# A change to a kernel

A Trainium2 kernel in raw Bass. Each change is traced through the code before it is run; then its result is given, and at the end why.

## The inputs

The reference program's inputs, by name, type and shape:

~~~text
x: float32 [8, 512, 512]
ctx_1024: float32 [8, 512, 512]
L0_attn_Wq: float32 [512, 512]
L0_attn_bq: float32 [512]
L0_attn_Wk: float32 [512, 512]
L0_attn_bk: float32 [512]
L0_attn_Wv: float32 [512, 512]
L0_attn_bv: float32 [512]
L0_attn_dist_emb: float32 [1023, 32]
L0_attn_Wo: float32 [512, 512]
L0_attn_bo: float32 [512]
L0_attn_ln_gamma: float32 [512]
L0_attn_ln_beta: float32 [512]
L0_xattn_Wq: float32 [16, 512, 64]
L0_xattn_bq: float32 [16, 64]
L0_xattn_Wk: float32 [16, 512, 64]
L0_xattn_bk: float32 [16, 64]
L0_xattn_Wv: float32 [16, 512, 64]
L0_xattn_bv: float32 [16, 64]
L0_xattn_Wo: float32 [1024, 512]
L0_xattn_bo: float32 [512]
L0_ffn_slot_query: float32 [1, 16, 512]
L0_ffn_d_Wq: float32 [512, 512]
L0_ffn_d_Wk: float32 [512, 512]
L0_ffn_d_Wv: float32 [512, 512]
L0_ffn_d_Wo: float32 [512, 512]
L0_ffn_d_bq: float32 [512]
L0_ffn_d_bk: float32 [512]
L0_ffn_d_bv: float32 [512]
L0_ffn_d_bo: float32 [512]
L0_ffn_c_Wq: float32 [512, 512]
L0_ffn_c_Wk: float32 [512, 512]
L0_ffn_c_Wv: float32 [512, 512]
L0_ffn_c_Wo: float32 [512, 512]
L0_ffn_c_bq: float32 [512]
L0_ffn_c_bk: float32 [512]
L0_ffn_c_bv: float32 [512]
L0_ffn_c_bo: float32 [512]
L0_ffn_e_ln_g: float32 [16, 512]
L0_ffn_e_ln_b: float32 [16, 512]
L0_ffn_e_W1: float32 [16, 512, 2048]
L0_ffn_e_b1: float32 [16, 2048]
L0_ffn_e_Wg: float32 [16, 512, 2048]
L0_ffn_e_bg: float32 [16, 2048]
L0_ffn_e_W2: float32 [16, 2048, 512]
L0_ffn_e_b2: float32 [16, 512]
~~~

## The kernel

This version passes the check below. Parts that the changes do not touch are left out, as marked.

~~~python
import concourse.bass as bass
from concourse import mybir
from contextlib import ExitStack
F32 = mybir.dt.float32
F32R = mybir.dt.float32r
ALU = mybir.AluOpType
ACT = mybir.ActivationFunctionType
AX = mybir.AxisListType
B, S, E = 8, 512, 512
P = 128
T4 = S // P
K4 = E // P
H = 16
D = E // H
HQ = P // D
# ... lines 16 to 31 left out
WIN = 640
SCALE_A = float(D) ** -0.5
BIG = 3.0e38
def self_attention(nc, dr, sem):
    with ExitStack() as ctx:
        def sb(name, shape, dt=F32):
            return ctx.enter_context(nc.sbuf_tensor(name, shape, dt))
        def ps(name, shape):
            return ctx.enter_context(nc.psum_tensor(name, shape, F32))
        xT = sb("a_xT", [P, K4, S])
        wq, wk, wv = (sb(f"a_w{n}", [P, K4, E]) for n in "qkv")
        cols = sb("a_cols", [P, H // HQ, 3])
# ... lines 44 to 62 left out
        bk = sb("a_bk", [P, XP])
        ps_b = ps("a_ps_b", [P, 3 * 512])
        ps_q, ps_k = ps_b[:, 128:128 + WIN], ps_b[:, 128 + WIN:128 + 2 * WIN]
# ... lines 66 to 68 left out
        ps_c = ps("a_ps_c", [P, 512])
# ... lines 70 to 72 left out
        def inside(g):
            return not isinstance(g, int) or 0 <= g < QUADS
        def steps(e, quad):
            for g in (-2, -1, 0):
                quad(g, g % 4)
            with e.Fori(1, QUADS - 7, 8) as g:
# ... lines 79 to 87 left out
        def _(sp):
            def settle():
                sp.sem_inc(sem["a_sp_waited"], 1)
            def write(g, j, h):
                for kind, st in (("q", stage_q), ("k", stage_k)):
                    sp.wait_ge(sem[f"a_{kind}_staged"], NT * g + T4 * h + T4)
                    settle()
# ... lines 95 to 100 left out
            def read(g, j, h):
                sp.wait_ge(sem[f"a_k_written{h % 2}"], 16 * (2 * g + h // 2 + 1))
                settle()
                free = NT * g + T4 * (h - 3)
                if counts(free):
                    sp.wait_ge(sem["a_summed"], free)
                    settle()
                sp.dma_start(rk[h][:, :, :], sheared("k", j, T4 * h, T4)).then_inc(sem[f"a_rk{h}"], 16)
                for half in range(2):
                    if half == 0:
                        sp.wait_ge(sem[f"a_q_written{h % 2}"], 16 * (2 * g + h // 2 + 1))
                        settle()
                    free = NT * g + T4 * (h - 2) + 2 * half + 2
                    if not (isinstance(g, int) and g == 0 and h < 2):
                        sp.wait_ge(sem["a_summed"], free)
                        settle()
                    n = 2 * (h % 2) + half
                    sp.dma_start(rq[n][:, :, :], sheared("q", j, T4 * h + 2 * half, 2)).then_inc(sem[f"a_rq{n}"], 16)
            def store(g, j):
                sp.wait_ge(sem["a_cx_out"], 2 * g + 2)
                settle()
                sp.dma_start(dr["a_ctxT"](g), v[(j + 3) % 4][:, :]).then_inc(sem["a_stored"], 16)
            def store_kv(g, n):
                sp.wait_ge(sem["a_kv_out"], 4 * g + n + 1)
                settle()
                sp.dma_start(dr[("b_k", "b_v")[n % 2]](2 * g + n // 2), kv[n % 2][:, :])\
                    .then_inc(sem[f"a_kv_stored{n % 2}"], 16)
            def quad(g, j):
                for h in range(HQ):
# ... lines 130 to 137 left out
                    if h == 0 and inside(g - 1):
                        store(g - 1, (j - 1) % 4)
            sp.sem_inc(sem["a_stored"], 16)
            for k in range(K4):
                sp.dma_start(xT[:, k, :], dr["xT"](0)[:, k, :]).then_inc(sem[f"a_x_in{k}"], 16)
                sp.dma_start(wq[:, k, :], dr["a_wq"][:, k, :]).then_inc(sem["a_wq_in"], 16)
            sp.dma_start(cols[:, :, :], dr["a_cols"]).then_inc(sem["a_cols_in"], 16)
# ... lines 145 to 160 left out
        def _(pe):
# ... lines 162 to 174 left out
            def turn(g, i):
                n = NT * g + i
                pe.wait_ge(sem["a_normed"], n + 1)
                if counts(n):
                    pe.wait_ge(sem["a_pt_out"], n)
                for r in range(T4):
                    mm = pe.transpose(ps_t[:, r * P:(r + 1) * P], sc[i % SC][:, r * P:(r + 1) * P], ident[:, :])
                mm.then_inc(sem["a_turned"], 1)
            def bands(g, j, i):
# ... lines 184 to 191 left out
                pe.matmul(ps_q[:, 0:384], qs[j % 2][:, h, rows], eq[:, w:w + 384], start=True, stop=True)
                if counts(free):
                    pe.wait_ge(sem["a_k_staged"], free)
                pe.matmul(ps_q[:, 384:WIN], qs[j % 2][:, h, rows], eq[:, w + 384:w + WIN], start=True, stop=True)
# ... lines 196 to 199 left out
            def project_qk(g, j, which, k):
# ... lines 201 to 211 left out
                mm = pe.matmul(ps_c[:, :], (wq, wk)[which][:, k, j * P:(j + 1) * P], xT[:, k, :],
# ... lines 213 to 215 left out
            def project_v(g, j, t):
                if t == 0:
                    pe.wait_ge(sem["a_lo"], 2 * g + 2)
                for k in range(K4):
                    mm = pe.matmul(ps_c[:, t * P:(t + 1) * P], xT[:, k, t * P:(t + 1) * P], wv[:, k, j * P:(j + 1) * P],
# ... lines 221 to 223 left out
            def context(g, j, half):
                pe.wait_ge(sem["a_pt_out"], NT * g + HALF * (half + 1))
                pe.wait_ge(sem["a_v_out"], g + 1)
                if half == 0 and inside(g + 2):
                    pe.wait_ge(sem["a_lo"], 2 * (g + 2) + 1)
                elif half == 0:
                    pe.wait_ge(sem["a_cx_out"], 2 * g)
                elif inside(g + 2):
                    pe.wait_ge(sem["a_v_out"], g + 3)
                else:
                    pe.wait_ge(sem["a_cx_out"], 2 * g + 1)
                for n in range(2):
                    for late in range(2):
                        for hh in range(2):
                            r, h, row = 2 * late + n, 2 * half + hh, D * (2 * late + hh)
                            mm = pe.matmul(ps_c[row:row + D, :], v[j][:, r * P + D * h:r * P + D * (h + 1)],
                                           pt[:, hh, r, :], start=(n == 0), stop=(n == 1))
                mm.then_inc(sem["a_cx_ready"], 1)
# ... lines 242 to 257 left out
            def quad(g, j):
                for i in range(NT):
# ... lines 260 to 272 left out
                    if i == CX_AT[1] and inside(g - 1):
                        context(g - 1, (j - 1) % 4, 1)
                    if i == CX_AT[0] and inside(g):
                        context(g, j, 0)
# ... lines 277 to 280 left out
                    if i >= LAG_A and inside(g):
                        turn(g, i - LAG_A)
                    elif i < LAG_A and inside(g - 1):
                        turn(g - 1, NT + i - LAG_A)
# ... lines 285 to 291 left out
        def _(act):
            def softexp(g, i):
                n = i % SC
                act.wait_ge(sem["a_summed"], NT * g + i + 1)
                act.activation(sc[n][:, :], sc[n][:, :], ACT.Exp, bias=mx[:, n:n + 1], scale=-1.0,
                               accum_out=sm[:, n:n + 1]).then_inc(sem["a_exped"], 1)
            def stage(g, j, i):
                h, t = i // T4, i % T4
                for kind, src, st in (("q", ps_q, stage_q), ("k", ps_k, stage_k)):
# ... lines 301 to 305 left out
            def high(g, j, which):
# ... lines 307 to 310 left out
                act.activation(hi["qk"[which]][:, :], ps_c[:, :], ACT.Identity, bias=cols[:, j, which:which + 1])\
                   .then_inc(sem["a_hi"], 1)
            def load_x(g):
                act.wait_ge(sem["a_v_ready"], g)
                for k in range(K4):
                    act.dma_start(xT[:, k, :], dr["xT"](g)[:, k, :]).then_inc(sem[f"a_x_in{k}"], 16)
            def kv_out(g, j, n):
# ... lines 318 to 320 left out
                if n % 2 == 0:
                    act.activation(kv[n % 2][:, :], ps_o[:, :], ACT.Identity, bias=bk[:, 2 * j + n // 2:2 * j + n // 2 + 1])\
# ... lines 323 to 330 left out
            def quad(g, j):
                for i in range(NT):
# ... lines 333 to 339 left out
                    if i in HI_AT and inside(g + 2):
                        high(g + 2, (j + 2) % 4, HI_AT.index(i))
                    if i == LOAD_AT and j == 2 and inside(g + 2) and not (isinstance(g, int) and g < 0):
                        load_x(g + 2)
# ... lines 344 to 352 left out
        def _(dve):
            def tables():
# ... lines 355 to 357 left out
                for i, dst in enumerate((eq, ek)):
                    x, rest, part = tab[i], tab[2 + i], rk[i][:, 0:2, :].rearrange("p a b -> p (a b)")
                    mask = emask[:, i:i + 1]
# ... lines 361 to 364 left out
                    dve.tensor_scalar(x, top.bitcast(F32), mask, None, ALU.mult).then_inc(sem["a_tab"], 1)
                    dve.wait_ge(sem["a_tab"], n + 3)
                    dve.tensor_scalar(part, rest, mask, None, ALU.mult).then_inc(sem["a_tab"], 1)
# ... lines 368 to 372 left out
            def low(g, j, which):
# ... lines 374 to 378 left out
                dve.scalar_tensor_tensor(lo[n][:, :], ps_c[:, :], cols[:, j, which:which + 1], hi[n][:, :].bitcast(F32),
                                         ALU.add, ALU.subtract).then_inc(sem["a_lo"], 1)
            def stack(g, j, n):
                h, part = STACKS[n]
                if n == 0:
                    dve.wait_ge(sem["a_lo"], 2 * g + 2)
                free = NT * (g - 2) + T4 * h + T4
                if part == 0 and counts(free):
                    dve.wait_ge(sem["a_score"], free)
                dst, kind, block = ((qs, "q", 1), (qs, "q", 3), (ks, "k", 2), (ks, "k", 3))[part]
                dve.tensor_copy(dst[j % 2][D * block:D * block + D, h, :], lo[kind][D * h:D * h + D, :].bitcast(F32))\
                   .then_inc(sem["a_lo_stacked"], 1)
            def v_out(g, j):
# ... lines 392 to 394 left out
                dve.tensor_copy(v[j][:, :], ps_c[:, :]).then_inc(sem["a_v_out"], 1)
# ... lines 396 to 420 left out
            def cx_out(g, j, half):
                rows, others = slice(64 * half, 64 * half + 64), slice(64 - 64 * half, 128 - 64 * half)
                moved = v[(j + 3) % 4]
                dve.wait_ge(sem["a_cx_ready"], 2 * g + half + 1)
                dve.tensor_copy(moved[rows, :], ps_c[others, :]).then_inc(sem["a_cx_moved"], 1)
                dve.wait_ge(sem["a_cx_moved"], 2 * g + half + 1)
                dve.scalar_tensor_tensor(moved[rows, :], ps_c[rows, :], cols[rows, j, 2:3], moved[rows, :],
                                         ALU.add, ALU.add).then_inc(sem["a_cx_out"], 1)
            def quad(g, j):
                for i in range(NT):
# ... lines 431 to 440 left out
                    if i == CX_OUT_AT[1] and inside(g - 1):
                        cx_out(g - 1, (j - 1) % 4, 1)
                    if i == CX_OUT_AT[0] and inside(g):
                        cx_out(g, j, 0)
                    if i == V_OUT_AT and inside(g + 1):
                        v_out(g + 1, (j + 1) % 4)
                    if i in HI_AT and inside(g + 2):
                        low(g + 2, (j + 2) % 4, HI_AT.index(i))
                    for n in range(NT):
                        late = (STACK_TICKS[n] - i) // NT
                        if STACK_TICKS[n] == i + NT * late and inside(g + 2 - late):
                            stack(g + 2 - late, (j + 2 - late) % 4, n)
# ... lines 453 to 456 left out
        def _(pool):
# ... lines 458 to 463 left out
            def stack(g, j, n, normed):
                h, part = STACKS[n]
                if counts(normed):
                    pool.wait_ge(sem["a_normed"], normed)
                    pool.sem_inc(sem["a_pool_waited"], 1)
                if n == 0:
                    pool.wait_ge(sem["a_hi"], 2 * g + 2)
                    pool.sem_inc(sem["a_pool_waited"], 1)
                free = NT * (g - 2) + T4 * h + T4
                if part == 0 and counts(free):
                    pool.wait_ge(sem["a_score"], free)
                    pool.sem_inc(sem["a_pool_waited"], 1)
                dst, kind, block = ((qs, "q", 0), (qs, "q", 2), (ks, "k", 0), (ks, "k", 1))[part]
                pool.tensor_copy(dst[j % 2][D * block:D * block + D, h, :], hi[kind][D * h:D * h + D, :].bitcast(F32))\
                    .then_inc(sem["a_hi_stacked"], 1)
                pool.wait_ge(sem["a_hi_stacked"], NT * g + n + 1)
                pool.sem_inc(sem["a_pool_waited"], 1)
            def quad(g, j):
                for i in range(NT):
# ... lines 483 to 486 left out
                    for n in range(NT):
                        late = (STACK_TICKS[n] - i) // NT
                        if STACK_TICKS[n] == i + NT * late and inside(g + 2 - late):
                            stack(g + 2 - late, (j + 2 - late) % 4, n, NT * g + i)
            steps(pool, quad)
A_SEMS = ["a_" + n for n in ["dve_waited", "pool_waited", "sp_waited", "wq_in", "wk_in", "wv_in", "cols_in", "tables_in",
                             "ident_in", "hi_stacked", "lo_stacked", "q_staged", "k_staged", "cx_out",
# ... lines 494 to 500 left out
def project_norm(nc, dr, sem, z, chunks, affine):
    with ExitStack() as ctx:
        def sb(name, shape, dt=F32):
            return ctx.enter_context(nc.sbuf_tensor(z + name, shape, dt))
# ... lines 505 to 526 left out
        def steps(e, step):
            for s in range(R):
                step(s, s)
            with e.Fori(R, UNITS - R, R) as s:
# ... lines 531 to 536 left out
        def early(s, n):
            return isinstance(s, int) and s < n
        block = ctx.enter_context(nc.Block())
        @block.sync
        def _(sp):
            def settle():
                sp.sem_inc(sem[z + "sp_waited"], 1)
            def load(u, j):
                if not early(u, R):
                    sp.wait_ge(sem[z + "projected"], u - R + 1)
                    settle()
                    sp.wait_ge(sem[z + "biased"], u - R + 1)
                    settle()
                sp.dma_start(cT[j][:, :, :], dr[z + "cT"](u)).then_inc(sem[f"{z}in{j}"], 16)
                sp.dma_start(x[j][:, :], dr[z + "x"](u)).then_inc(sem[f"{z}in{j}"], 16)
            def store(u, j):
                sp.wait_ge(sem[z + "y"], u + 1)
                settle()
                sp.dma_start(dr[z + "y"](u), y[j][:, :]).then_inc(sem[f"{z}stored{j}"], 16)
                sp.wait_ge(sem[z + "yT"], u + 1)
                settle()
                sp.dma_start(dr[z + "yT"](u), yT[j][:, :, :]).then_inc(sem[f"{z}stored{j}"], 16)
            def step(s, j):
                if has(s, 0):
                    load(s, j)
                if has(s, R - 1):
                    store(s - (R - 1), (j + 1) % R)
# ... lines 564 to 576 left out
        def _(pe):
# ... lines 578 to 584 left out
            def turn(u, j):
                pe.wait_ge(sem[z + "y"], u + 1)
                if not early(u, 2):
                    pe.wait_ge(sem[z + "yT"], u - 1)
                for k in range(K4):
                    mm = pe.transpose(ps_y[j % 2][:, k * P:(k + 1) * P], y[j][:, k * P:(k + 1) * P], ident[:, :])
                mm.then_inc(sem[z + "turned"], 1)
            def step(s, j):
                if has(s, 0):
                    project(s, j)
                if has(s, TURN):
                    turn(s - TURN, (j - TURN) % R)
# ... lines 597 to 667 left out
        def _(act):
            def std(u, j, r):
                act.wait_ge(sem[f"{z}var{r}"], u + 1)
                act.activation(st[j][:, r, 8:9], st[j][:, r, 7:8], ACT.Sqrt, bias=eps[:, r:r + 1])\
                   .then_inc(sem[f"{z}std{r}"], 1)
            def norm(u, j, r):
# ... lines 674 to 677 left out
                act.activation(dst[:, :], h[j][:, :], ACT.Identity, bias=st[j][:, r, 10:11],
# ... lines 679 to 685 left out
                    std(s - SHIFT, (j - SHIFT) % R, 1)
                if has(s, SCALES1):
                    norm(s - SCALES1, (j - SCALES1) % R, 1)
            act.wait_ge(sem[z + "eps"], 2)
            steps(act, step)
def norm_sems(z):
    return [z + n for n in ["sp_waited", "pool_waited", "dve_waited", "const_in", "projected", "biased", "biased_h", "y", "yT",
                            "summed", "turned", "shifted", "scaled", "normed", "eps", "bn0", "bn1",
                            "var0", "var1", "std0", "std1", "inv0", "inv1", "scales0", "scales1"]
            + [f"in{j}" for j in range(8)] + [f"stored{j}" for j in range(8)]]
KD = 64
XH = 16
XW = XH * KD
PAIRS = B * (XH // 2)
NP = 2 * T4
XP = XH // 2
SCALE_B = float(KD) ** -0.5
def cross_attention(nc, dr, sem):
    with ExitStack() as ctx:
        def sb(name, shape, dt=F32):
            return ctx.enter_context(nc.sbuf_tensor(name, shape, dt))
# ... lines 707 to 714 stand in the diff
        sc = [[sb(f"b_sc{j}{i}", [P, S]) for i in range(NP)] for j in range(2)]
        mx, sm, inv = ([sb(f"b_{n}{j}", [P, NP]) for j in range(2)] for n in ("mx", "sm", "inv"))
        pt = sb("b_pt", [P, 2, T4, S])
        cx = [sb(f"b_cx{i}", [P, S]) for i in range(2)]
        mask = sb("b_mask", [P, S])
        ident = sb("b_ident", [P, P])
        ps_s = [ps(f"b_ps_s{i}", [P, 512]) for i in range(4)]
        ps_t = [ps(f"b_ps_t{i}", [P, 512]) for i in range(2)]
        ps_q = ps("b_ps_q", [P, 512])
        ps_c = ps("b_ps_c", [P, 512])
        def width(i):
            return (i // 2 + 1) * P
# ... lines 727 to 737 stand in the diff
            return isinstance(n, int) and n < k
        block = ctx.enter_context(nc.Block())
        @block.sync
# ... lines 741 to 757 stand in the diff
                    settle()
                sp.dma_start(kT[j % 2][:, :], dr["b_k"](n)).then_inc(sem[f"b_k_in{j % 2}"], 16)
            def load_v(n, j):
                if not early(n, 2):
                    sp.wait_ge(sem["b_cx_ready"], n - 1)
                    settle()
                sp.dma_start(v[j % 2][:, :, :].rearrange("p t n -> p (t n)"), dr["b_v"](n))\
                    .then_inc(sem[f"b_v_in{j % 2}"], 16)
            def store(n, j):
                sp.wait_ge(sem["b_cx_out"], n + 1)
# ... lines 768 to 801 stand in the diff
                if i == 0:
                    pe.wait_ge(sem["b_q_out"], n + 1)
                    pe.wait_ge(sem[f"b_k_in{j % 2}"], (n - j % 2) * 8 + 16)
                if not (early(n, 1) and i == 0):
                    pe.wait_ge(sem["b_summed"], NP * n + i)
                for t in (i // 2, i // 2 + 1):
                    for h in range(2):
                        r = slice(KD * h, KD * (h + 1))
                        pe.matmul(ps_s[t % 2 * 2 + h][:, 0:width(2 * t)], qT[j % 2][r, t * P:(t + 1) * P],
                                  kT[j % 2][r, 0:width(2 * t)], start=True, stop=True).then_inc(sem["b_score"], 1)
            def turn(n, j, i):
                pe.wait_ge(sem["b_normed"], NP * n + i + 1)
                if not (early(n, 1) and i < 2):
                    pe.wait_ge(sem["b_pt_out"], NP * n + i - 1)
                for r in range(i // 2 + 1):
                    mm = pe.transpose(ps_t[i % 2][:, r * P:(r + 1) * P], sc[j % 2][i][:, r * P:(r + 1) * P], ident[:, :])
                mm.then_inc(sem["b_turned"], 1)
            def context(n, j):
                pe.wait_ge(sem["b_pt_out"], NP * n + NP)
                pe.wait_ge(sem[f"b_v_in{j % 2}"], (n - j % 2) * 8 + 16)
                if not early(n, 1):
                    pe.wait_ge(sem["b_cx_out"], n)
                for r in range(T4):
                    for h in range(2):
                        mm = pe.matmul(ps_c[KD * h:KD * (h + 1), r * P:S], v[j % 2][:, r, KD * h:KD * (h + 1)],
                                       pt[:, h, r, r * P:S], start=(r == 0), stop=(r == T4 - 1))
                mm.then_inc(sem["b_cx_ready"], 1)
            def pair(n, j):
                for i in range(NP):
# ... lines 831 to 844 stand in the diff
            def q_out(n, j):
# ... lines 846 to 852 stand in the diff
                               bias=mx[j % 2][:, i:i + 1], scale=-1.0,
                               accum_out=sm[j % 2][:, i:i + 1]).then_inc(sem["b_exped"], 1)
            def cx_out(n, j):
# ... lines 856 to 874 stand in the diff
                c = S - width(i)
                dve.wait_ge(sem["b_score"], NP * n + i + 1)
                if not early(n, 2):
                    dve.wait_ge(sem["b_turned"], NP * (n - 2) + i + 1)
                dve.sem_inc(sem["b_dve_waited"], 1)
                dve.tensor_tensor_reduce(out=sc[j % 2][i][:, 0:width(i)], in0=ps_s[i % 4][:, 0:width(i)],
                                         in1=mask[:, c:S], scale=-SCALE_B, scalar=BIG, op0=ALU.add, op1=ALU.min,
                                         accum_out=mx[j % 2][:, i:i + 1]).then_inc(sem["b_summed"], 1)
            def invert(n, j, i):
                dve.wait_ge(sem["b_exped"], NP * n + i + 1)
                dve.reciprocal(inv[j % 2][:, i:i + 1], sm[j % 2][:, i:i + 1]).then_inc(sem["b_inverse"], 1)
            def pt_out(n, i):
                h, t = i % 2, i // 2
                dve.wait_ge(sem["b_turned"], NP * n + i + 1)
                if i == 0 and not early(n, 1):
                    dve.wait_ge(sem["b_cx_ready"], n)
                dve.tensor_copy(pt[:, h, 0:t + 1, t * P:(t + 1) * P],
                                ps_t[i % 2][:, 0:width(i)].rearrange("p (r n) -> p r n", n=P))\
                   .then_inc(sem["b_pt_out"], 1)
            def pair(n, j):
                for half in (0, 4):
                    if inside(n):
                        for i in range(half, half + 4):
                            add_max(n, j, i)
                    for i in range(half, half + 4):
                        if not early(n, 1):
                            pt_out(n - 1, i)
# ... lines 902 to 908 stand in the diff
            def norm(n, j, i):
                pool.wait_ge(sem["b_inverse"], NP * n + i + 1)
                pool.sem_inc(sem["b_pool_waited"], 1)
                pool.tensor_scalar(sc[j % 2][i][:, 0:width(i)], sc[j % 2][i][:, 0:width(i)], inv[j % 2][:, i:i + 1],
                                   None, ALU.mult).then_inc(sem["b_normed"], 1)
            with pool.Fori(0, PAIRS, 2) as n:
                for j in range(2):
# ... lines 916 to 922 stand in the diff
HS = H * NS
SB = NS * B
SCALE_F = float(D) ** -0.5
def loop(e, n, step, lag):
    for s in range(2):
        step(s, s)
    with e.Fori(2, n - 2, 2) as s:
        for j in range(2):
            step(s + j, j)
    for s in range(n - 2, n + lag):
        step(s, s % 2)
def inside(s, lag, n):
    return not isinstance(s, int) or 0 <= s - lag < n
def early(s, n):
    return isinstance(s, int) and s < n
def norm_and_slots(nc, dr, sem, first):
    with ExitStack() as ctx:
        def sb(name, shape, dt=F32):
            return ctx.enter_context(nc.sbuf_tensor("f_" + name, shape, dt))
        def ps(name, shape):
            return ctx.enter_context(nc.psum_tensor("f_" + name, shape, F32))
# ... lines 944 to 952 left out
        bias = sb("bias", [P, E])
# ... lines 954 to 962 left out
        cols = sb("cols", [P, 3, K4])
# ... lines 964 to 968 left out
        wq, wkT = (mixed[:, 2 * i:2 * i + 2, :, :].rearrange("p b k n -> p (b k n)").rearrange("p (k n) -> p k n", k=K4)
                   for i in range(2))
        o, h = x[0], x[1]
        cx = x[2][:, :].rearrange("p (k n) -> p k n", k=K4)
# ... lines 973 to 981 left out
        def _(sp):
            def settle():
                sp.sem_inc(sem["f_sp_waited"], 1)
            def load(u):
                if u >= CT:
                    sp.wait_ge(sem["f_projected"], u - CT + 1)
                    settle()
                if u >= R:
                    sp.wait_ge(sem["f_y"], u - R + 1)
                    settle()
                sp.dma_start(cT[u % CT][:, :, :], dr["nb_cT"](u)).then_inc(sem[f"f_in{u % R}"], 16)
                sp.dma_start(x[u % R][:, :], dr["nb_x"](u)).then_inc(sem[f"f_in{u % R}"], 16)
            def store(b):
                sp.wait_ge(sem["f_y"], T4 * b + T4)
                settle()
                sp.dma_start(dr["x2_out"](b), y[b % 2][:, :, :]).then_inc(sem[f"f_stored{b % 2}"], 16)
                sp.wait_ge(sem["f_yT"], T4 * b + T4)
                settle()
                sp.dma_start(dr["x2T_out"](b), yT[b % 2][:, :, :]).then_inc(sem[f"f_stored{b % 2}"], 16)
# ... lines 1001 to 1003 left out
            sp.dma_start(bias[:, :], dr["nb_bo"]).then_inc(sem["f_bias_in"], 16)
# ... lines 1005 to 1007 left out
            for tile, n in ((wq, "d_wq"), (sqT[:, :, :], "sqT"), (cols[:, :, :], "d_cols"), (wkT, "d_wkT")):
                sp.dma_start(tile, dr[n]).then_inc(sem["f_setup_in"], 16)
            for u in range(CT, UNITS):
# ... lines 1011 to 1019 left out
                if u == UNITS // 2 + 6:
                    sp.dma_start(first["bias"][:, :, :, :], dr["e_bias"]).then_inc(sem["d_const_in"], 16)
                if u % T4 == 2 and u >= 2 * T4:
                    store((u - 2 * T4) // T4)
            for b in range(B - 2, B):
                store(b)
            sp.wait_ge(sem["f_o"], 2)
            settle()
# ... lines 1028 to 1032 left out
        def _(pe):
# ... lines 1034 to 1040 left out
            def turn(u):
                pe.wait_ge(sem["f_y"], u + 1)
                if u:
                    pe.wait_ge(sem["f_yT"], u)
                for k in range(K4):
                    mm = pe.transpose(ps_y[:, k * P:(k + 1) * P], y[u // T4 % 2][:, u % T4, k * P:(k + 1) * P], ident[:, :])
                mm.then_inc(sem["f_turned"], 1)
            def queries():
                pe.wait_ge(sem["f_setup_in"], 64)
                for m in range(K4):
                    for k in range(K4):
                        mm = pe.matmul(ps_m[:, 0, m * NS:(m + 1) * NS], wq[:, k, m * P:(m + 1) * P], sqT[:, k, :],
                                       start=(k == 0), stop=(k == K4 - 1))
                mm.then_inc(sem["f_q_ready"], 1)
            def folded():
                pe.wait_ge(sem["f_qd"], 1 + K4 * HQ)
                for m in range(K4):
                    mm = pe.matmul(ps_m[64 * (m % 2):64 * (m % 2) + 64, 1, m // 2:m // 2 + 1],
                                   qd[:, m, :, :].rearrange("p h s -> p (h s)"), cols[:, 1, m:m + 1],
# ... lines 1060 to 1097 left out
            for s in range(STEPS):
# ... lines 1099 to 1106 left out
                if 0 <= s - 2 < UNITS:
                    turn(s - 2)
# ... lines 1109 to 1125 left out
            for m in range(K4):
                mm = pe.matmul(ps_s[:, 1, :], cx[:, m, :], wo[:, m, :], start=(m == 0), stop=(m == K4 - 1))
# ... lines 1128 to 1133 left out
        def _(pool):
            pool.wait_ge(sem["f_bias_in"], 16)
            for u in range(UNITS):
                pool.wait_ge(sem[f"f_in{u % R}"], 32 * (u // R) + 32)
                pool.sem_inc(sem["f_pool_waited"], 1)
                pool.tensor_tensor(x[u % R][:, :], x[u % R][:, :], bias[:, :], ALU.add).then_inc(sem["f_biased"], 1)
        @block.vector
        def _(dve):
# ... lines 1142 to 1171 left out
            def spread():
# ... lines 1173 to 1175 left out
                for m in range(K4):
                    for hh in range(HQ):
                        r = slice(D * hh, D * (hh + 1))
                        dve.tensor_scalar(qd[r, m, hh, :], ps_m[r, 0, m * NS:(m + 1) * NS], cols[r, 0, m:m + 1], None,
# ... lines 1180 to 1230 left out
            for m in range(K4):
                ins = dve.tensor_scalar(cx[:, m, :], ps_s[:, 0, m * SB:(m + 1) * SB], cols[:, 2, m:m + 1], None, ALU.add)
# ... lines 1233 to 1249 left out
        def _(act):
            def std(u):
                act.wait_ge(sem["f_var"], u + 1)
                act.activation(st[u % R][:, 8:9], st[u % R][:, 7:8], ACT.Sqrt, bias=eps[:, :]).then_inc(sem["f_std"], 1)
            def norm(u):
# ... lines 1255 to 1259 left out
                act.activation(y[b % 2][:, t, :], x[u % R][:, :], ACT.Identity, bias=st[u % R][:, 10:11],
                               scale=st[u % R][:, 9:10]).then_inc(sem["f_y"], 1)
            def softexp(b):
                j = b % 2
                for i in range(2):
                    act.wait_ge(sem["f_max"], 2 * b + i + 1)
                    act.activation(sc[j][:, i, :], sc[j][:, i, :], ACT.Exp, bias=sm[j][:, i, 0:1], scale=-1.0,
# ... lines 1267 to 1285 left out
            act.activation(ns[:, 8:9], ns[:, 7:8], ACT.Sqrt, bias=eps[:, :]).then_inc(sem["f_o_std"], 1)
F_SEMS = ["f_" + n for n in ["sp_waited", "pool_waited", "dve_waited", "const_in", "bias_in", "setup_in", "end_in",
                             "projected", "biased", "summed", "bn", "var", "std", "inv", "scales", "y", "turned", "yT",
                             "q_ready", "qd", "cb_ready", "cb", "a_ready", "a", "scored", "scaled", "max", "exped",
                             "sum_inv", "probs", "probs_turned", "pt", "mixed", "mixed_out", "cx_ready", "cx", "o_ready",
# ... lines 1291 to 1295 left out
def experts(nc, dr, sem, first):
    with ExitStack() as ctx:
        def sb(name, shape, dt=F32):
            return ctx.enter_context(nc.sbuf_tensor("d_" + name, shape, dt))
# ... lines 1300 to 1304 left out
        hT, bias, ident = first["hT"], first["bias"], first["ident"]
# ... lines 1306 to 1316 left out
        def _(sp):
            def settle():
                sp.sem_inc(sem["d_sp_waited"], 1)
            def step(e, j):
                if not early(e, 2):
                    sp.wait_ge(sem["d_wide"], 2 * e - 3)
                    settle()
                if not early(e, 1):
                    sp.dma_start(w1[j][:, :, :], dr["w1"](e)).then_inc(sem[f"d_w1_in{j}"], 16)
                if not early(e, 2):
                    sp.wait_ge(sem["d_wide"], 2 * e - 2)
                    settle()
                if not early(e, 1):
                    sp.dma_start(wg[j][:, :, :], dr["wg"](e)).then_inc(sem[f"d_wg_in{j}"], 16)
                if not early(e, 2):
                    sp.wait_ge(sem["d_narrow"], e - 1)
                    settle()
# ... lines 1334 to 1365 left out
        def _(dve):
            def step(e, j):
# ... lines 1368 to 1374 left out
                for i in range(2):
                    dve.wait_ge(sem["d_turned"], 2 * e + i + 1)
                    dve.tensor_tensor(act_in[:, i, :, :],
                                      ps_t[:, i, :].rearrange("p (n r) -> p n r", r=32)[:, :, 0:B],
                                      bias[:, e, i, :].unsqueeze(2).to_broadcast([P, FC, B]), ALU.add)\
# ... lines 1380 to 1423 left out
def slots_to_tokens(nc, dr, sem):
    with ExitStack() as ctx:
        def sb(name, shape, dt=F32):
            return ctx.enter_context(nc.sbuf_tensor("e_" + name, shape, dt))
# ... lines 1428 to 1430 left out
        cols = sb("cols", [P, 3, K4])
# ... lines 1432 to 1440 left out
        xT = [sb(f"xT{i}", [P, K4, S]) for i in range(2)]
# ... lines 1442 to 1454 left out
        def _(sp):
            def settle():
                sp.sem_inc(sem["e_sp_waited"], 1)
            def load(b, j):
                if not early(b, 2):
                    sp.wait_ge(sem["e_scored"], b - 1)
                    settle()
                    sp.wait_ge(sem["e_xb"], b - 1)
                    settle()
                sp.dma_start(xT[j][:, :, :], dr["x2T"](b)).then_inc(sem[f"e_in{j}"], 16)
                sp.dma_start(x[j][:, :, :], dr["x2"](b)).then_inc(sem[f"e_in{j}"], 16)
            def store(b, j):
                sp.wait_ge(sem["e_normed"], b + 1)
                settle()
                sp.dma_start(dr["out"](b), h[j][:, :, :]).then_inc(sem[f"e_stored{j}"], 16)
            def step(s, j):
                if inside(s, -1, B):
                    load(s + 1, 1 - j)
                if inside(s, 1, B):
                    store(s - 1, 1 - j)
            for j in range(2):
                sp.sem_inc(sem[f"e_stored{j}"], 16)
            for tile, n in ((o[:, :], "o1"), (y[:, :], "y_all"), (b2[:, :], "e_b2"), (ident[:, :], "ident"),
                            (wk[:, :, :], "c_wk"), (wv[:, :, :], "c_wv"), (cols[:, :, :], "c_cols"),
# ... lines 1479 to 1487 left out
        def _(pe):
# ... lines 1489 to 1522 left out
            def scores(b, j):
# ... lines 1524 to 1526 left out
                for t in range(T4):
                    for k in range(K4):
                        mm = pe.matmul(ps_s[:, t // 2, (t % 2) * HS:(t % 2 + 1) * HS], xT[j][:, k, t * P:(t + 1) * P],
# ... lines 1530 to 1532 left out
            def turn(b, j):
                pe.wait_ge(sem["e_probs"], b + 1)
                if not early(b, 1):
                    pe.wait_ge(sem["e_pt"], b)
                for i in range(2):
                    for t in range(T4):
                        mm = pe.transpose(ps_t[:, i, t * P:(t + 1) * P], sc[j][:, t, i * P:(i + 1) * P], ident[:, :])
                mm.then_inc(sem["e_turned"], 1)
# ... lines 1541 to 1549 left out
            def step(s, j):
                if inside(s, 0, B):
                    scores(s, j)
                if inside(s, 1, B):
                    turn(s - 1, 1 - j)
# ... lines 1555 to 1572 left out
        def _(dve):
# ... lines 1574 to 1580 left out
            for m in range(K4):
                dve.tensor_copy(bq[:, m, :], cols[:, 0, m:m + 1].to_broadcast([P, P])).then_inc(sem["e_bq"], 1)
# ... lines 1583 to 1585 left out
            for i, dst in enumerate((kd, vd)):
                dve.wait_ge(sem["e_kv_ready"], i + 1)
                for m in range(K4):
                    for hh in range(HQ):
                        r = slice(D * hh, D * (hh + 1))
                        dve.tensor_scalar(dst[r, m, :, hh, :],
                                          ps_s[r, i, m * SB:(m + 1) * SB].rearrange("p (s b) -> p b s", b=B),
                                          cols[r, 1 + i, m:m + 1], None, ALU.add).then_inc(sem["e_kd"], 1)
# ... lines 1594 to 1665 left out
        def _(act):
            fold_out(act, 1, lambda d, s: act.activation(d, s, ACT.Copy))
            def step(s, j):
# ... lines 1669 to 1677 left out
                if inside(s, 1, B):
                    act.wait_ge(sem["e_var"], b + 1)
                    act.activation(st[i][:, :, 8:9], st[i][:, :, 7:8], ACT.Sqrt, bias=eps[:, :])\
                       .then_inc(sem["e_std"], 1)
                    act.wait_ge(sem["e_scales"], b + 1)
                    for t in range(T4):
                        ins = act.activation(h[i][:, t, :], h[i][:, t, :], ACT.Identity, bias=st[i][:, t, 10:11],
# ... lines 1685 to 1710 left out
        "c_bo": bc("c_bo"), "out": lambda b: out[b].rearrange("(t p) e -> p t e", p=P),
    }
def attention_views(nc, t, x1T):
    chunks = lambda ap: ap.rearrange("(k p) n -> p k n", p=P)
    group = lambda n, per: (lambda q: chunks(t[n][q % per]))
    batch = lambda ap, per: (lambda q: chunks(ap[q // per]))
    scratch = lambda name, shape: nc.dram_tensor(name, shape, F32).ap()
    col = lambda ap: (lambda u: ap[u // T4].rearrange("(k p) (t n) -> t p k n", p=P, n=P)[u % T4])
    tok = lambda ap: (lambda u: ap.rearrange("b (t p) e -> (b t) p e", p=P)[u])
    bc = lambda ap: ap.partition_broadcast(P)
    ctx1, ctx2 = scratch("ctx1", (QUADS, P, S)), scratch("ctx2", (PAIRS, P, S))
    kv2 = [scratch(n, (PAIRS, P, S)) for n in ("k2", "v2")]
    x1, x2, x2T = (scratch(n, (B, S, E)) for n in ("x1", "x2", "x2T"))
    whole = lambda ap: ap.rearrange("(b m) p s -> b (m p) s", b=B)
    dr = {
        "ident": t["ident"], "emask": t["emask"], "dist_rev": t["dist_rev"], "dist_fwd": t["dist_fwd"],
        "xT": batch(t["xT"], QUADS // B), "a_cols": t["a_cols"],
        "a_band_q": scratch("band_q", (2, HQ, P, T4, WIN)),
        "a_band_k": scratch("band_k", (2, HQ, P, T4, WIN)), "a_ctxT": lambda q: ctx1[q],
        "a_oc": batch(t["ctxT"], QUADS // B), "b_wkv": lambda i: t["b_wkv"][i], "b_bk": t["b_bk"],
        "b_k": lambda q: kv2[0][q], "b_v": lambda q: kv2[1][q],
# ... lines 1732 to 1738 stand in the diff
        "x2T_out": lambda b: x2T[b].rearrange("(k p) s -> p k s", p=P),
    }
    for n in "qkv":
        dr["a_w" + n] = chunks(t["a_w" + n])
    dr["b_wq"] = lambda q: t["b_wq"][q % (PAIRS // B)]
    return dr, x2, x2T
def program(nc, t, out):
    shared = {}
    def run(phase, names, *more, last=()):
        sems = {n: nc.alloc_semaphore(n) for n in names}
        phase(nc, dr, {**sems, **shared}, *more)
        sems.update({n: shared.pop(n) for n in last})
        nc.clear_and_free_semaphores(list(sems.values()))
        nc.all_engine_barrier()
    x1T = nc.dram_tensor("x1T", (B, E, S), F32).ap()
    dr, x2, x2T = attention_views(nc, t, x1T)
    dr.update(ffn_views(nc, t, x2, x2T, out))
    run(self_attention, A_SEMS)
    run(project_norm, norm_sems("na_"), "na_", K4, True)
    run(cross_attention, B_SEMS)
    with ExitStack() as ctx:
        def sb(name, shape):
            return ctx.enter_context(nc.sbuf_tensor("d_" + name, shape, F32))
        first = {"w1": sb("w10", [P, K4, F]), "wg": sb("wg0", [P, K4, F]), "hT": sb("hT", [P, K4, SB + 24]),
                 "bias": sb("bias", [P, NS, 2, FC]), "ident": sb("ident", [P, P])}
        shared.update({n: nc.alloc_semaphore(n) for n in FIRST_SEMS})
        run(norm_and_slots, F_SEMS, first)
        run(experts, D_SEMS, first, last=FIRST_SEMS)
    run(slots_to_tokens, E_SEMS)
def kernel(**inputs):
    import numpy as np
    import concourse.bacc as _bacc
    from concourse.bass_utils import run_bass_kernel_spmd as _run
    nc = _bacc.Bacc("TRN2", target_bir_lowering=False, num_devices=1, dynamic_dma_scratch_size=2048)
    a = {}
    c = np.ascontiguousarray
    i = {k: np.asarray(v) for k, v in inputs.items()}
    a["x"] = i["x"]
    a["xT"] = c(i["x"].transpose(0, 2, 1))
    a["ctxT"] = c(i["ctx_1024"].transpose(0, 2, 1))
    for n in "qkv":
        a[f"a_w{n}"] = i[f"L0_attn_W{n}"]
    a["a_cols"] = c(np.stack([i[f"L0_attn_b{n}"].reshape(-1, P) for n in "qkv"]).transpose(2, 1, 0))
    w = {n: i[f"L0_xattn_W{n}"].reshape(-1, 2, K4, P, KD).transpose(0, 3, 2, 1, 4).reshape(-1, P, K4 * P) for n in "qkv"}
# ... lines 1783 to 1789 stand in the diff
    for n, rows in (("dist_fwd", table), ("dist_rev", table[::-1])):
        d = np.zeros((1024, D), np.float32)
        d[:1023] = rows
        a[n] = c(np.tile(d.T, (4, 1)))
    block = np.arange(P) // D
    a["emask"] = c(np.stack([block < 2, block % 2 == 0], axis=1).astype(np.float32))
    a["ident"] = np.eye(P, dtype=np.float32)
    mask = np.zeros((P, S), np.float32)
    mask[:, S - P:] = np.where(np.tril(np.ones((P, P), bool)), 0.0, -1e30)
    a["mask"] = mask
    for n in ("d_Wq", "d_Wv", "d_Wo", "c_Wk", "c_Wv", "c_Wo"):
        a[n] = i["L0_ffn_" + n]
    for n in ("d_Wk", "c_Wq"):
        a[n + "T"] = c(i["L0_ffn_" + n].T)
    for z in "dc":
        a[z + "_cols"] = c(np.stack([i[f"L0_ffn_{z}_b{n}"].reshape(4, P) for n in "qkv"]).transpose(2, 0, 1))
        a[z + "_bo"] = i[f"L0_ffn_{z}_bo"]
    a["slots"] = c(i["L0_ffn_slot_query"][0])
    a["sqT"] = c(i["L0_ffn_slot_query"][0].T)
    for n in ("e_ln_g", "e_ln_b", "e_b2", "e_W1", "e_Wg", "e_W2"):
        a[n] = i["L0_ffn_" + n]
    a["e_bias"] = c(np.stack([i["L0_ffn_e_b1"], i["L0_ffn_e_bg"]], axis=1)
                    .reshape(NS, 2, FQ, 4, P).transpose(4, 0, 1, 3, 2).reshape(P, NS, 2, FC))
# ... lines 1813 to 1817 left out
~~~

## The check

Each version is built for the chip and then run in the instruction-level simulator with its race detector on. The run must end, and the outputs must be finite and agree with the reference within bounds. A version can fail by a data race, a semaphore race, a deadlock, NaN or inf, wrong values, a read of memory that it has not written, or a refusal by the build. The simulator fills memory that was never written with NaN and refuses most reads of bytes that still belong to an earlier tile.

## Change 1, to the kernel above

~~~diff
--- before.py
+++ after.py
@@ -707,8 +707,8 @@
         def ps(name, shape):
             return ctx.enter_context(nc.psum_tensor(name, shape, F32))
         xT = [sb(f"b_xT{i}", [P, K4, S]) for i in range(2)]
-        wq = [sb(f"b_wq{i}", [P, K4, P]) for i in range(2)]
-        cols = [sb(f"b_cols{i}", [P, 2]) for i in range(4)]
+        wq = sb("b_wq", [P, XP, K4, P])
+        cols = sb("b_cols", [P, XP, 2])
         qT = [sb(f"b_qT{i}", [P, S]) for i in range(2)]
         kT = [sb(f"b_kT{i}", [P, S]) for i in range(2)]
         v = [sb(f"b_v{i}", [P, T4, P]) for i in range(2)]
@@ -727,11 +727,11 @@
         def steps(e, pair):
             for n in range(4):
                 pair(n, n)
-            with e.Fori(4, PAIRS - 12, 8) as n:
-                for j in range(8):
-                    pair(n + j, j % 4)
-            for n in range(PAIRS - 12, PAIRS + 1):
-                pair(n, n % 4)
+            with e.Fori(4, PAIRS - 28, 16) as n:
+                for j in range(16):
+                    pair(n + j, (4 + j) % 16)
+            for n in range(PAIRS - 28, PAIRS + 1):
+                pair(n, n % 16)
         def inside(n):
             return not isinstance(n, int) or 0 <= n < PAIRS
         def early(n, k):
@@ -741,17 +741,11 @@
         def _(sp):
             def settle():
                 sp.sem_inc(sem["b_sp_waited"], 1)
-            def load_q(n, j):
-                if not early(n, 2):
-                    sp.wait_ge(sem["b_q_ready"], n - 1)
+            def load_x(n, j):
+                if not early(n, 16):
+                    sp.wait_ge(sem["b_q_ready"], n - 8)
                     settle()
-                s = sem[f"b_in{j % 2}"]
-                sp.dma_start(wq[j % 2][:, :, :].rearrange("p k n -> p (k n)"), dr["b_wq"](n)).then_inc(s, 16)
-                sp.dma_start(xT[j % 2][:, :, :], dr["x1T"](n)).then_inc(s, 16)
-                if not early(n, 4):
-                    sp.wait_ge(sem["b_cx_out"], n - 3)
-                    settle()
-                sp.dma_start(cols[j][:, :], dr["b_cols"](n)).then_inc(s, 16)
+                sp.dma_start(xT[j // XP][:, :, :], dr["x1T"](n)).then_inc(sem[f"b_in{j // XP}"], 16)
             def load_k(n, j):
                 if not early(n, 2):
                     sp.wait_ge(sem["b_score"], NP * (n - 1))
@@ -768,34 +762,37 @@
                 settle()
                 sp.dma_start(dr["b_cxT"](n), cx[j % 2][:, :]).then_inc(sem[f"b_stored{j % 2}"], 16)
             def pair(n, j):
+                if j % XP == 0 and inside(n + XP):
+                    load_x(n + XP, (j + XP) % 16)
+                if not early(n, 2):
+                    store(n - 2, (j - 2) % 16)
                 if inside(n + 2):
-                    load_q(n + 2, (j + 2) % 4)
-                if not early(n, 2):
-                    store(n - 2, (j - 2) % 4)
-                if inside(n + 2):
-                    load_k(n + 2, (j + 2) % 4)
+                    load_k(n + 2, (j + 2) % 16)
                 if inside(n + 1) and not early(n, 1):
-                    load_v(n + 1, (j + 1) % 4)
-            load_q(0, 0)
+                    load_v(n + 1, (j + 1) % 16)
+            load_x(0, 0)
+            sp.dma_start(wq[:, 0, :, :].rearrange("p k n -> p (k n)"), dr["b_wq"](0)).then_inc(sem["b_wq_in0"], 16)
+            sp.dma_start(cols[:, :, :], dr["b_cols"]).then_inc(sem["b_const_in"], 16)
             load_k(0, 0)
             sp.dma_start(ident[:, :], dr["ident"]).then_inc(sem["b_const_in"], 16)
             sp.dma_start(mask[:, :], dr["mask"]).then_inc(sem["b_const_in"], 16)
-            load_q(1, 1)
             load_k(1, 1)
+            for m in range(1, XP):
+                sp.dma_start(wq[:, m, :, :].rearrange("p k n -> p (k n)"), dr["b_wq"](m)).then_inc(sem["b_wq_in"], 16)
             load_v(0, 0)
             load_v(1, 1)
             steps(sp, pair)
-            store(PAIRS - 1, (PAIRS - 1) % 4)
+            store(PAIRS - 1, (PAIRS - 1) % 16)
             for i in range(2):
                 sp.wait_ge(sem[f"b_stored{i}"], 16 * (PAIRS // 2))
         @block.tensor
         def _(pe):
             def project_q(n, j, k):
                 if k == 0:
-                    pe.wait_ge(sem[f"b_in{j % 2}"], (n - j % 2) * 24 + 48)
+                    pe.wait_ge(sem[f"b_in{j // XP}"], n - j + 16)
                     if not early(n, 1):
                         pe.wait_ge(sem["b_q_out"], n)
-                mm = pe.matmul(ps_q[:, :], wq[j % 2][:, k, :], xT[j % 2][:, k, :], start=(k == 0), stop=(k == K4 - 1))
+                mm = pe.matmul(ps_q[:, :], wq[:, j % XP, k, :], xT[j // XP][:, k, :], start=(k == 0), stop=(k == K4 - 1))
                 if k == K4 - 1:
                     mm.then_inc(sem["b_q_ready"], 1)
             def scores(n, j, i):
@@ -831,14 +828,16 @@
                     if i in (0, 4) and inside(n):
                         scores(n, j, i)
                     if not early(n, 1):
-                        turn(n - 1, (j - 1) % 4, i)
+                        turn(n - 1, (j - 1) % 16, i)
                     if i in Q_OF_PAIR and inside(n + 1):
-                        project_q(n + 1, (j + 1) % 4, Q_OF_PAIR.index(i))
+                        project_q(n + 1, (j + 1) % 16, Q_OF_PAIR.index(i))
                 if not early(n, 1):
-                    context(n - 1, (j - 1) % 4)
+                    context(n - 1, (j - 1) % 16)
+            pe.wait_ge(sem["b_wq_in0"], 16)
             for k in range(K4):
                 project_q(0, 0, k)
-            pe.wait_ge(sem["b_const_in"], 32)
+            pe.wait_ge(sem["b_wq_in"], 16 * (XP - 1))
+            pe.wait_ge(sem["b_const_in"], 48)
             steps(pe, pair)
         @block.scalar
         def _(act):
@@ -846,7 +845,7 @@
                 act.wait_ge(sem["b_q_ready"], n + 1)
                 if not early(n, 2):
                     act.wait_ge(sem["b_score"], NP * (n - 1))
-                act.activation(qT[j % 2][:, :], ps_q[:, :], ACT.Identity, bias=cols[j][:, 0:1]).then_inc(sem["b_q_out"], 1)
+                act.activation(qT[j % 2][:, :], ps_q[:, :], ACT.Identity, bias=cols[:, j % XP, 0:1]).then_inc(sem["b_q_out"], 1)
             def softexp(n, j, i):
                 act.wait_ge(sem["b_summed"], NP * n + i + 1)
                 act.activation(sc[j % 2][i][:, 0:width(i)], sc[j % 2][i][:, 0:width(i)], ACT.Exp,
@@ -856,19 +855,19 @@
                 act.wait_ge(sem["b_cx_ready"], n + 1)
                 if not early(n, 2):
                     act.wait_ge(sem[f"b_stored{j % 2}"], (n - j % 2) * 8)
-                act.activation(cx[j % 2][:, :], ps_c[:, :], ACT.Identity, bias=cols[j][:, 1:2]).then_inc(sem["b_cx_out"], 1)
+                act.activation(cx[j % 2][:, :], ps_c[:, :], ACT.Identity, bias=cols[:, j % XP, 1:2]).then_inc(sem["b_cx_out"], 1)
             def pair(n, j):
                 for i in range(NP):
                     if inside(n):
                         softexp(n, j, i)
                     if i == 3 and not early(n, 2):
-                        cx_out(n - 2, (j - 2) % 4)
+                        cx_out(n - 2, (j - 2) % 16)
                 if inside(n + 1):
-                    q_out(n + 1, (j + 1) % 4)
-            act.wait_ge(sem["b_in0"], 48)
+                    q_out(n + 1, (j + 1) % 16)
+            act.wait_ge(sem["b_const_in"], 48)
             q_out(0, 0)
             steps(act, pair)
-            cx_out(PAIRS - 1, (PAIRS - 1) % 4)
+            cx_out(PAIRS - 1, (PAIRS - 1) % 16)
         @block.vector
         def _(dve):
             def add_max(n, j, i):
@@ -902,7 +901,7 @@
                         if inside(n) and i % 2:
                             invert(n, j, i - 1)
                             invert(n, j, i)
-            dve.wait_ge(sem["b_const_in"], 32)
+            dve.wait_ge(sem["b_const_in"], 48)
             steps(dve, pair)
         @block.gpsimd
         def _(pool):
@@ -916,7 +915,7 @@
                     for i in range(NP):
                         norm(n + j, j, i)
 Q_OF_PAIR = [1, 2, 5, 7]
-B_SEMS = (["b_dve_waited", "b_pool_waited", "b_sp_waited", "b_const_in", "b_in0", "b_in1", "b_k_in0", "b_k_in1", "b_v_in0", "b_v_in1",
+B_SEMS = (["b_dve_waited", "b_pool_waited", "b_sp_waited", "b_const_in", "b_in0", "b_wq_in0", "b_wq_in", "b_in1", "b_k_in0", "b_k_in1", "b_v_in0", "b_v_in1",
            "b_q_ready", "b_q_out", "b_cx_out", "b_stored0", "b_stored1", "b_score", "b_summed", "b_exped",
            "b_inverse", "b_normed", "b_turned", "b_pt_out", "b_cx_ready"])
 NS = 16
@@ -1732,7 +1731,7 @@
         "na_wo": chunks(t["attn_Wo"]), "na_bo": bc(t["attn_bo"]), "gamma": bc(t["attn_ln_gamma"]),
         "beta": bc(t["attn_ln_beta"]), "na_cT": col(whole(ctx1)), "na_x": tok(t["x"]), "na_y": tok(x1),
         "na_yT": col(x1T),
-        "mask": t["mask"], "x1T": batch(x1T, PAIRS // B), "b_cols": lambda q: t["b_cols"][q % (PAIRS // B)],
+        "mask": t["mask"], "x1T": batch(x1T, PAIRS // B), "b_cols": t["b_cols"],
         "b_cxT": lambda q: ctx2[q],
         "nb_wo": chunks(t["xattn_Wo"]), "nb_bo": bc(t["xattn_bo"]), "nb_cT": col(whole(ctx2)), "nb_x": tok(x1),
         "x2_out": lambda b: x2[b].rearrange("(t p) e -> p t e", p=P),
@@ -1783,7 +1782,7 @@
     a["b_wq"] = c(w["q"])
     a["b_wkv"] = c(np.concatenate([w["k"], w["v"]], axis=2))
     a["b_bk"] = c(i["L0_xattn_bk"].reshape(-1, P).T)
-    a["b_cols"] = c(np.stack([i[f"L0_xattn_b{n}"].reshape(-1, P) for n in "qv"], axis=2))
+    a["b_cols"] = c(np.stack([i[f"L0_xattn_b{n}"].reshape(-1, P) for n in "qv"], axis=2).transpose(1, 0, 2))
     for n in ("attn_Wo", "attn_bo", "attn_ln_gamma", "attn_ln_beta", "xattn_Wo", "xattn_bo"):
         a[n] = i["L0_" + n]
     table = i["L0_attn_dist_emb"]
~~~

### Trace

1. Hunks in order.
 - Tiles: `wq` becomes one `[P, XP, K4, P]` tile and `cols` one `[P, XP, 2]`.
 - `steps`: the loop is now `Fori(4, PAIRS - 28, 16)`, with j taken modulo 16.
 - SP: `load_q` becomes `load_x`, once per 8 pairs into `xT[j // XP]` on `b_in{j // XP}`. The wq slices load once on `b_wq_in0` and `b_wq_in`, and cols loads once on `b_const_in`.
 - PE: `project_q` has a new wait and new indices; two start-up waits are added or raised.
 - ACT: biases index `cols[:, j % XP, ...]`, and the start waits for `b_const_in` 48.
 - DVE: the start wait is 48.
 - `B_SEMS` gains two names.
 - `b_cols` loses its per-pair lambda, and the host array is transposed.

2. Loop cover. PAIRS = 8·8 = 64 and XP = 8. The prologue runs n = 0..3. The Fori runs bases 4 and 20 (end 36, step 16), covering 4..35. The epilogue is `range(36, 65)`, covering 36..64. Inside the loop j is `(4 + j) % 16`. Base 4 gives n = 4 with 4, and n = 19 with 3; base 20 gives 20 % 16 = 4. So j equals n mod 16 everywhere, and n = 64 has j = 0. Pool keeps its own `Fori(0, PAIRS, 2)` with j modulo 2, whose parity agrees. Cover is exact.

3. Is every group of x loaded once, into the right slot? `load_x(0, 0)` fills `xT[0]`. Pair 0 calls `load_x(8, 8)` into `xT[1]`. Pair 8 (first trip, offset 4, j = 8) calls `load_x(16, 0)` into `xT[0]`, and pair 16 (offset 12, j = 0) calls `load_x(24, 8)`. Pairs 24 and 32 in the second trip load 32 and 40; epilogue pairs 40 and 48 load 48 and 56. Pair 56 asks for `inside(64)`, which is false, and pair 64 likewise. In the Fori the highest trigger is n = 32, so the always-true `inside` for registers loads nothing beyond 40. The source is `batch(x1T, 8)`, batch n // 8, matching the group.

4. Can a load overwrite x still being read? `load_x(n)` waits `b_q_ready` >= n - 8 unless n is an int below 16. For n = 16 the wait is 8, and the increment sits on the matmul with k = K4 - 1 of each projection, so projections 0..7, all the readers of `xT[0]`, have finished. MATMULs complete in program order by the Trainium skill's TensorE page, so the last increment covers the k = 0..2 matmuls. For n = 24 the wait is 16, covering projections 8..15 on `xT[1]`. For n = 56 it is 48, again all of the previous tenant. Loads 0 and 8 are first uses.

5. Does PE wait for the right load? `pe.wait_ge(sem[f"b_in{j // XP}"], n - j + 16)`:
 - n = 0..7 gives 16 on `b_in0`; n = 8..15 gives 16 on `b_in1`.
 - n = 16 (j = 0) gives 32 on `b_in0`, and n = 24 (j = 8) gives 32 on `b_in1`.
 - n = 63 (j = 15) gives 64 on `b_in1`, whose loads are 8, 24, 40 and 56, four in all, 64.
 
 In the loop the call is `project_q(n + 1, (j + 1) % 16)`; pair 15 passes (16, 0), which wraps properly.

6. Could one `b_in` semaphore hold two loads in flight, so a wait is met by partial counts? The Trainium skill's DMA page warns that intermediate values prove nothing when two in-flight DMAs share a semaphore. Load 16 on `b_in0` is issued only after `b_q_ready` reaches 8, which follows PE's waits for projections 0..7 at 16. So the first load had landed and all waits at 16 were past before the next increment. `settle()` follows the SP wait as elsewhere. No overlap exists.

7. One-time loads. `b_wq_in0` receives one DMA and PE waits 16 before `project_q(0, 0, k)`, which reads only `wq[:, 0]`. `b_wq_in` receives m = 1..7, seven DMAs, 112, and PE waits `16 * (XP - 1)` = 112 before `steps`, where projection 1 first reads `wq[:, 1]`. `b_const_in` receives cols, ident and mask, 48. ACT waits 48 before `q_out(0, 0)`, PE before its first transpose, DVE before reading mask. Each wait asks for the full sum, so partial completions cannot satisfy it. Neither wq nor cols is written again, so the removed waits on `b_q_ready` n - 1 and `b_cx_out` n - 3 protected buffers that no longer rotate.

8. Did other buffers depend on those removed SP waits? `load_k` has its own `b_score` wait, `load_v` has `b_cx_ready`, and `store` has `b_cx_out`. The `b_k_in` and `b_v_in` increments are ordered behind the PE waits through those same counts, and ACT's `b_stored` wait through `b_cx_out`. Each stands alone.

9. Deadlock. SP's start-up loads are all early and do not wait. At pair 8 SP waits for `b_q_ready` 8, made by PE in pair 6; k is already issued through 9 and v through 8, so PE is not held. `store(n - 2)` needs `cx_out(n - 2)` on ACT in pair n, which needs scores of n; their k was issued at SP pair n - 2. Projection 16 occurs in PE pair 15, its load issued at SP pair 8. There is no cycle.

10. Indices and data. `cols[:, j % XP, 1:2]` in `cx_out(n - 2, (j - 2) % 16)` gives (n - 2) mod 8; the last call has 15 % 8 = 7. `q_out` and `wq` use the same residue, matching the old `q % (PAIRS // B)`. On the host the stack is (8, 128, 2), and `.transpose(1, 0, 2)` makes (128, 8, 2), the tile's shape. Passing `t["b_cols"]` whole has the same form as `"a_cols": t["a_cols"]`. The slice `wq[:, m, :, :]` flattens to a contiguous 512 elements, matching each host w row of K4·P.

11. Space and build. wq grows from 4 KiB to 16 KiB per partition; printed tiles total near 100 KiB against about 208. Two more semaphores stay small. A 16-fold unroll makes more register expressions per trip; how registers are allotted is not printed, and nothing visible fails there. The end of the phase leaves no unwaited DMA: load 56, every wq load and the constants are all waited.

12. Weighing: no fault is found. The riskiest new access is the reload of `xT[0]` at pair 8 while projections proceed, closed by `sp.wait_ge(sem["b_q_ready"], n - 8)`. The forecast is a pass, with residual doubt over the larger unrolled loop in the builder.

Verdict before the run: it passes the check (chance of passing: 91 in 100).

### Result

The version passed the check. It also gave the right result on a Trainium2 chip.

## Why change 1 passed

A near version deadlocked:

~~~text
DeadlockException: Deadlock detected!
simulate(): machine quiescent with 17 timeline(s) still parked — deadlock:
  Core 0: SP waits for PE, PE waits for SP.
  The program has branches, so an instruction said to be still to come may never run.
  Core 0: SP is stuck at I-19470 (EventSemaphore, just before kernel.py:753): b_score (Sem117) is 28 and must be >= 32. PE I-20233 (Matmult, kernel.py:807) would add 1, but comes 9 instructions after I-20221, where PE is stuck; 355 more instructions would add to it.
  Core 0: P
~~~

From that version to this one:

~~~diff
--- before.py
+++ after.py
@@ -829,7 +829,7 @@
                         scores(n, j, i)
                     if not early(n, 1):
-                        turn(n - 1, (j - 1) % 4, i)
+                        turn(n - 1, (j - 1) % 16, i)
                     if i in Q_OF_PAIR and inside(n + 1):
-                        project_q(n + 1, (j + 1) % 4, Q_OF_PAIR.index(i))
+                        project_q(n + 1, (j + 1) % 16, Q_OF_PAIR.index(i))
                 if not early(n, 1):
                     context(n - 1, (j - 1) % 16)
~~~

The riskiest place is the PE wait for a rotated x tile: `pe.wait_ge(sem[f"b_in{j // XP}"], n - j + 16)`. The formula holds only if j is n modulo 16. The calls `project_q(n + 1, (j + 1) % 16, ...)` ensure that, so projection 4 has j = 4 and waits for 16 on `b_in0`, which load 0 supplies.

The near version passed `(j + 1) % 4`. In PE pair 3 projection 4 then has j = 0 and waits for 4 - 0 + 16 = 20 on `b_in0`, which holds 16. The next increment there comes from load 16, issued by SP in pair 8.

The message fits. Three pairs of 8 scores plus 4 from i = 0 of pair 3 give `b_score` 28, and `Q_OF_PAIR[0]` is 1, so PE stops before scores at i = 4. SP stands in `load_k` for n = 5, waiting for 8·4 = 32. The printed part does not name PE's semaphore; the counts single it out. The `turn` line also differs, but it uses only `j % 2`, the same under modulo 4 and 16.

The deciding rule comes from the code: the wait value must be one that the semaphore reaches through loads that SP can issue while PE stands at that wait.

The trace in hindsight. The forecast was right. Step 5 decided it: it evaluated the wait at n = 0..7, 8..15, 16, 24 and 63, and checked the wrap at `(j + 1) % 16`, the expression on which the near version fails. Step 9 adds that SP's load at pair 8 needs `b_q_ready` 8 from PE pair 6, and step 3 supplies the load schedule. Step 1 miscounts PE's start-up waits: three are added or raised, `b_wq_in0`, `b_wq_in` and `b_const_in`, not two; step 7 covers all three, so the verdict is untouched. Step 7 is also too narrow where it says that the removed waits protected buffers that no longer rotate: the old `b_q_ready` wait guarded `xT` as well, which still rotates once per group, and step 4 checks the wait that replaces it. Step 11 left a doubt about registers for the 16-fold unroll, because that allotment is not printed; the passing build settles it. The right result on the chip came from that run, apart from the simulator's pass.

To carry over. When a buffer is reloaded once per group and a wait value is computed from n - j, check that every call passes j with the new modulus, and evaluate the wait at the first n where the old and new moduli differ.
